# A change to a kernel

A Trainium2 kernel in raw Bass. Each change is traced through the code before it is run; then its result is given, and at the end why.

## The inputs

The reference program's inputs, by name, type and shape:

~~~text
x: float32 [3125, 256]
src: int32 [50000]
dst: int32 [50000]
edge_type_8: int32 [50000]
node_type_4: int32 [3125]
L0_gnn_Wk: float32 [4, 256, 256]
L0_gnn_bk: float32 [4, 256]
L0_gnn_Wq: float32 [4, 256, 256]
L0_gnn_bq: float32 [4, 256]
L0_gnn_Wv: float32 [4, 256, 256]
L0_gnn_bv: float32 [4, 256]
L0_gnn_Wa: float32 [4, 256, 256]
L0_gnn_ba: float32 [4, 256]
L0_gnn_rel_att: float32 [8, 8, 32, 32]
L0_gnn_rel_msg: float32 [8, 8, 32, 32]
L0_gnn_rel_pri: float32 [8, 8]
L0_gnn_skip: float32 [4]
L0_ffn_Wr: float32 [256, 8]
L0_ffn_br: float32 [8]
L0_ffn_ln_g: float32 [8, 256]
L0_ffn_ln_b: float32 [8, 256]
L0_ffn_W1: float32 [8, 256, 1024]
L0_ffn_b1: float32 [8, 1024]
L0_ffn_W2: float32 [8, 1024, 256]
L0_ffn_b2: float32 [8, 256]
L1_gnn_W1: float32 [256, 256]
L1_gnn_b1: float32 [256]
L1_gnn_W2: float32 [256, 256]
L1_gnn_b2: float32 [256]
L1_gnn_W_ih: float32 [768, 256]
L1_gnn_b_ih: float32 [768]
L1_gnn_W_hh: float32 [768, 256]
L1_gnn_b_hh: float32 [768]
L1_ffn_W_gat: float32 [256, 16]
L1_ffn_att_src: float32 [4, 4]
L1_ffn_att_dst: float32 [4, 4]
L1_ffn_b_gat: float32 [16]
L1_ffn_ln_gamma: float32 [16]
L1_ffn_ln_beta: float32 [16]
L1_ffn_W1: float32 [4, 256, 512]
L1_ffn_b1: float32 [4, 512]
L1_ffn_W2: float32 [4, 512, 256]
L1_ffn_b2: float32 [4, 256]
L1_ffn_edge_index: int32 [2, 32768]
~~~

## The kernel

This version passes the check below. Parts that the changes do not touch are left out, as marked.

~~~python
from contextlib import ExitStack, contextmanager
import numpy as np
import concourse.bass as bass
import concourse.mybir as mybir
F32 = mybir.dt.float32
BF16 = mybir.dt.bfloat16
I32 = mybir.dt.int32
U16 = mybir.dt.uint16
ALU = mybir.AluOpType
ACT = mybir.ActivationFunctionType
AX = mybir.AxisListType.X
P = 128
# ... lines 13 to 18 left out
SLOTS = 8
HALF = SLOTS // 2
# ... lines 21 to 27 left out
    def __init__(self, eng, sem, base=0):
        self.eng, self.sem, self.base, self.n = eng, sem, base, 0
# ... lines 30 to 34 left out
    def step(self, ins):
        self.inc(ins)
        self.wait()
def peeled(eng, n, body):
    body(0, True, n == 1)
    if n > 2:
        with eng.Fori(1, n - 1, 1) as i:
            body(i, False, False)
    if n > 1:
        body(n - 1, False, True)
def led(eng, n, body):
    body(0, True)
    if n > 1:
        with eng.Fori(1, n, 1) as i:
            body(i, False)
# ... lines 50 to 62 left out
    used = []
    def sem(name):
        used.append(g.nc.alloc_semaphore(name))
        return used[-1]
    with ExitStack() as scope, g.nc.Block() as block:
        g.shared, g.block, g.scope, outer, g.sem = True, block, scope, g.sem, sem
        yield
    g.shared, g.sem = False, outer
# ... lines 71 to 80 left out
    g.count_f = g.sb("count_f", [P, 256])
# ... lines 82 to 85 left out
    counted = g.sem("counted")
    converted = g.sem("converted")
    block = g.block
# ... lines 89 to 104 left out
    def _(dve):
        dve.wait_ge(counted, 1)
        dve.tensor_copy(g.count_f[:, :], count_i[:, :]).then_inc(converted, 1)
        dve.tensor_copy(g.count_bf[:, :], count_i[:, :]).then_inc(converted, 1)
        dve.wait_ge(converted, 2)
# ... lines 110 to 115 left out
    ctx = g.scope
    def sb(name, shape, dt=F32):
        return ctx.enter_context(nc.sbuf_tensor(f"{tag}_{name}", shape, dt))
# ... lines 119 to 121 left out
    hot = sb("hot", [P, 2, lanes, digits], BF16)
# ... lines 123 to 128 left out
    tiles = (digits - 1) // per_tile if per_tile else 1
# ... lines 130 to 147 left out
    padded = g.sem(f"{tag}_padded")
# ... lines 149 to 151 left out
    block = g.block
    @block.sync
    def _(sp):
        sp.dma_start(words[:, :], words_in).then_inc(loaded, 16)
        sp.wait_ge(filled, 1)
        sp.dma_start(out_dram.rearrange("(p c) o -> p (c o)", p=P), fill[:, :]).then_inc(padded, 16)
        sp.wait_ge(padded, 16)
    @block.vector
    def _(dve):
        ch = Chain(dve, dchain)
# ... lines 162 to 219 left out
        ch.step(dve.scalar_tensor_tensor(out=t0[:, :], in0=t1[:, :], scalar=float(out_chunks), in1=t0[:, :],
                                         op0=ALU.mult, op1=ALU.add))
# ... lines 222 to 248 left out
    def _(pool):
        pool.memset(fill[:, :], PAD_WORD).then_inc(filled, 1)
@phase
def scatter_words(g, tag, words, place_at, out_dram, chunks):
    ctx = g.scope
    at = ctx.enter_context(g.nc.sbuf_tensor(f"{tag}_at", [P, SLOTS], I32))
    what = ctx.enter_context(g.nc.sbuf_tensor(f"{tag}_what", [P, SLOTS], I32))
    staged = g.sem(f"{tag}_staged")
    scattered = [g.sem(f"{tag}_scattered{b}") for b in range(SLOTS)]
    block = g.block
# ... lines 259 to 303 left out
def pack_typed(g, e, src, dst, etype):
# ... lines 305 to 308 left out
    ctx = g.scope
    def sb(name):
        return ctx.enter_context(nc.sbuf_tensor(f"{e.tag}_{name}", [P, e.raw_chunks], I32))
# ... lines 312 to 315 left out
    block = g.block
    @block.sync
    def _(sp):
        sp.wait_ge(blank, 3)
        for to, of in ((s, src), (d, dst), (t, etype)):
            sp.dma_start(to[0:rows, :], of.rearrange("(p c) -> p c", p=rows)).then_inc(loaded, 16)
# ... lines 322 to 327 left out
        ch = Chain(dve, chain)
# ... lines 329 to 334 left out
def pack_looped(g, e, edge_index):
# ... lines 336 to 339 left out
    ctx = g.scope
    def sb(name):
        return ctx.enter_context(nc.sbuf_tensor(f"{e.tag}_{name}", [P, e.raw_chunks], I32))
# ... lines 343 to 347 left out
    block = g.block
    @block.sync
    def _(sp):
        sp.wait_ge(blank, 2)
        for to, k in ((s, 0), (d, 1)):
            sp.dma_start(to[:, 0:cols], edge_index[k, :].rearrange("(p c) -> p c", p=P)).then_inc(loaded, 16)
    @block.gpsimd
    def _(pool):
        pool.wait_ge(blank, 2)
        for x in (s, d):
            pool.iota(x[:, cols:cols + g.tiles], pattern=[[1, g.tiles]], base=0,
                      channel_multiplier=g.tiles).then_inc(looped, 1)
# ... lines 360 to 365 left out
        ch = Chain(dve, chain)
        ch.step(dve.tensor_scalar(d[:, :], d[:, :], NODE_BITS, None, ALU.logical_shift_left))
        ch.step(dve.tensor_tensor(e.packed[:, :], s[:, :], d[:, :], ALU.bitwise_or))
def make_graph(g, tag, edges, raw_chunks, typed):
# ... lines 370 to 372 left out
    used = (edges + g.tiles * (P - 1)) // P
    heads_step = 2 * SLOTS if typed else 4 * SLOTS
    e.chunks = cdiv(used, heads_step) * heads_step
# ... lines 376 to 381 left out
def build(nc, ins, out):
    nodes, dim = ins["x"].shape
    g = Program()
    g.shared = False
    g.nc, g.nodes, g.dim, g.tiles = nc, nodes, dim, cdiv(nodes, P)
    with ExitStack() as ctx:
        g.sb = lambda name, shape, dt=F32: ctx.enter_context(nc.sbuf_tensor(name, shape, dt))
        g.sem = lambda name: ctx.enter_context(nc.semaphore(name))
        g.passed = {nc.vector.engine: g.sem("passed_dve"), nc.gpsimd.engine: g.sem("passed_pool"),
                    nc.scalar.engine: g.sem("passed_act"), nc.tensor.engine: g.sem("passed_pe")}
        make_constants(g)
        hgt = make_graph(g, "hgt", ins["src"].shape[0], 400, True)
        gat = make_graph(g, "gat", ins["L1_ffn_edge_index"].shape[1] + g.tiles * P, 288, False)
        build_rest(g, ins, out, hgt, gat)
# ... lines 396 to 402 stand in the diff
    e.keep_b = g.sb(f"{e.tag}_keep_b", [P, n])
    e.tile = g.sb(f"{e.tag}_tile", [1, n], I32)
@phase
def derive_edges(g, e):
# ... lines 407 to 409 left out
    ctx = g.scope
    def sb(name):
        return ctx.enter_context(nc.sbuf_tensor(f"{e.tag}_{name}", [P, n], I32))
    w, before, after, dst, t0 = sb("w"), sb("before"), sb("after"), sb("dsts"), sb("dt0")
# ... lines 414 to 417 left out
    block = g.block
    @block.sync
    def _(sp):
        sp.dma_start(w[:, :], words[:, 0:n]).then_inc(loaded, 16)
        sp.wait_ge(blank, 2)
        sp.dma_start(before[1:P, :], words[0:P - 1, 0:n]).then_inc(loaded, 16)
        sp.dma_start(before[0:1, 1:n], words[P - 1:P, 0:n - 1]).then_inc(loaded, 16)
        sp.dma_start(after[0:P - 1, :], words[1:P, 0:n]).then_inc(loaded, 16)
        sp.dma_start(after[P - 1:P, 0:n - 1], words[0:1, 1:n]).then_inc(loaded, 16)
    @block.vector
    def _(dve):
# ... lines 429 to 431 left out
        ch = Chain(dve, chain)
        ch.inc(dve.tensor_scalar(e.src_row[:, :], w[:, :], NODE_MASK, None, ALU.bitwise_and))
        ch.inc(dve.tensor_scalar(dst[:, :], w[:, :], NODE_BITS, NODE_MASK, ALU.logical_shift_right,
# ... lines 435 to 437 left out
        ch.wait()
        ch.inc(dve.tensor_tensor(e.keep_f[:, :], w[:, :], before[:, :], ALU.is_equal))
        ch.inc(dve.tensor_tensor(e.keep_b[:, :], w[:, :], after[:, :], ALU.is_equal))
        if e.typed:
# ... lines 442 to 448 stand in the diff
        ch.step(dve.tensor_scalar(t0[:, :], dst[:, :], 7, None, ALU.logical_shift_right))
        ch.step(dve.tensor_scalar(e.tile[:, :], t0[0:1, :], float(g.tiles - 1), None, ALU.min))
@phase
def load_nodes(g, x, to):
    nc = g.nc
# ... lines 454 to 456 left out
    block = g.block
    @block.vector
    def _(dve):
        dve.memset(to[:, whole:g.tiles, :], 0.0).then_inc(blank, 1)
    @block.sync
    def _(sp):
        sp.dma_start(to[:, 0:whole, :], x[0:whole * P, :].rearrange("(t p) d -> p t d", p=P)).then_inc(loaded, 16)
        sp.wait_ge(blank, 1)
        sp.dma_start(to[0:g.nodes - whole * P, whole, :], x[whole * P:g.nodes, :]).then_inc(loaded, 16)
        sp.wait_ge(loaded, 32)
@phase
def layernorm(g, tag, src, dst):
    nc = g.nc
    tiles = g.tiles
    ctx = g.scope
    def sb(name, shape):
        return ctx.enter_context(nc.sbuf_tensor(f"{tag}_{name}", shape, F32))
    stats = sb("stats", [P, tiles, 6])
    mean, diff, var, std, rstd = (sb(n, [P, tiles, 1]) for n in ("mean", "diff", "var", "std", "rstd"))
    counted = g.sem(f"{tag}_stats")
# ... lines 477 to 480 left out
    block = g.block
    @block.vector
    def _(dve):
        with dve.Fori(0, tiles, 1) as t:
            dve.bn_stats(stats[:, bass.ds(t, 1), :], src[:, bass.ds(t, 1), :]).then_inc(counted, 1)
        dve.wait_ge(counted, tiles)
        ch = Chain(dve, chain)
# ... lines 488 to 492 left out
        ch.step(dve.scalar_tensor_tensor(out=diff[:, :, :], in0=diff[:, :, :], scalar=0.25,
                                         in1=diff[:, :, :], op0=ALU.mult, op1=ALU.mult))
        ch.step(dve.scalar_tensor_tensor(out=var[:, :, :], in0=var[:, :, :], scalar=1.0 / g.dim,
                                         in1=diff[:, :, :], op0=ALU.mult, op1=ALU.add))
# ... lines 497 to 505 left out
    def _(act):
        act.wait_ge(var_ready, 1)
        act.activation(std[:, :, :], var[:, :, :], ACT.Sqrt).then_inc(std_ready, 1)
# ... lines 509 to 513 left out
    ctx = g.scope
# ... lines 515 to 517 left out
    block = g.block
    @block.sync
    def _(sp):
        sp.wait_ge(blank, 1)
        with nc.allow_non_contiguous_dma("one word per node"):
            sp.dma_start(kind[:, 0:whole], node_type[0:whole * P].rearrange("(t p) -> p t", p=P)).then_inc(
                loaded, 16)
            sp.dma_start(kind[0:g.nodes - whole * P, whole:whole + 1],
                         node_type[whole * P:g.nodes].rearrange("(p o) -> p o", o=1)).then_inc(loaded, 16)
    @block.vector
    def _(dve):
        dve.memset(kind[:, :], 0).then_inc(blank, 1)
        dve.wait_ge(loaded, 32)
        dve.tensor_tensor(type_hot[:, :, :], kind[:, :].unsqueeze(2).to_broadcast(shape),
                          g.count_f[:, 0:types].unsqueeze(1).to_broadcast(shape),
                          ALU.is_equal).then_inc(made, 1)
        dve.wait_ge(made, 1)
@phase
def hgt_project(g, ins, y, type_hot, q, k_table, v_table):
    nc = g.nc
    types, dim, _ = ins["L0_gnn_Wk"].shape
    rels, heads, dk, _ = ins["L0_gnn_rel_att"].shape
    halves = dim // P
    hh = heads // halves
    wide = 3 * dim
    ctx = g.scope
    def sb(name, shape, dt=F32):
        return ctx.enter_context(nc.sbuf_tensor(f"hp_{name}", shape, dt))
# ... lines 546 to 552 left out
    hot = sb("hot", [P, types])
# ... lines 554 to 572 left out
    block = g.block
    @block.sync
    def _(sp):
# ... lines 576 to 584 left out
        for n, m in enumerate((ins["L0_gnn_rel_att"], ins["L0_gnn_rel_msg"])):
            for h in range(heads):
                at = h % hh * dk
                sp.dma_start(rel[at:at + dk, n, h // hh, :, at:at + dk],
                             m[:, h].rearrange("r d e -> d r e")).then_inc(s["rel_loaded"], 16)
        def body(t, first):
            sp.wait_ge(s["rel_even"], t * (steps // 2) + steps // 2)
            sp.wait_ge(s["rel_odd"], t * (steps // 2) + steps // 2)
            for n, table in enumerate((k_table, v_table)):
                sp.dma_start(table.rearrange("(r n) d -> n r d", r=rels)[bass.ds(t * P, P), :, :],
                             kr[:, n, :, :]).then_inc(s["kv_stored"], 16)
# ... lines 596 to 602 left out
        ch = Chain(dve, s["chain"])
# ... lines 604 to 652 left out
    def _(pe):
        pe.wait_ge(s["rel_ready"], 1)
        def body(t, first):
# ... lines 656 to 664 left out
            for c0, c1 in ((0, 512), (512, wide)):
                pe.matmul(p_qkv[:, c0:c1], hot_t[:, :], bias[:, c0:c1], start=True, stop=False)
                for k in range(types):
                    for h in range(halves):
                        last = k == types - 1 and h == halves - 1
# ... lines 670 to 688 left out
def gather_rows(pool, g, chunks, sources, staged, used, stage_base=0, used_base=0):
    k = len(sources)
    def body(i, first):
        for h in range(2):
            if not first:
                gate(pool, g, used, i * SLOTS + (used_base + (h + 1) * HALF - SLOTS))
            for rows, stage, _, _, _ in sources:
                pool.tensor_copy(stage[:, h * HALF:(h + 1) * HALF].bitcast(U16),
                                 rows[:, bass.ds(i * SLOTS + h * HALF, HALF)].bitcast(U16)).then_inc(staged, 1)
            gate(pool, g, staged, i * (2 * k) + (stage_base + (h + 1) * k))
            for b in range(h * HALF, (h + 1) * HALF):
                for _, stage, table, slots, gathered in sources:
                    pool.indirect_dma_start(
# ... lines 702 to 707 stand in the diff
    hot = ctx.enter_context(g.nc.sbuf_tensor(f"{tag}_hot", [P, deep, P], F32))
    hot_t = ctx.enter_context(g.nc.sbuf_tensor(f"{tag}_hot_t", [P, deep, P], F32))
    p_hot = ctx.enter_context(g.nc.psum_tensor(f"{tag}_p_hot", [P, 2, 512], F32))
    p_rows = ctx.enter_context(g.nc.psum_tensor(f"{tag}_p_rows", [P, 2, 512], F32))
    hot_made, turned, copied, found = (g.sem(f"{tag}_{k}") for k in ("hot_made", "turned", "copied", "found"))
    def make_hot(dve, c, k, first):
        if not (first and k < deep):
            dve.wait_ge(turned, c + (1 - deep))
        dve.tensor_scalar(hot[:, k % deep, :], g.count_f[:, 0:P], e.local[:, bass.ds(c, 1)], None,
                          ALU.is_equal).then_inc(hot_made, 1)
    def turn(pe, c, k, first):
        pe.wait_ge(hot_made, c + 1)
        if not (first and k < 2):
            pe.wait_ge(copied, c - 1)
        pe.transpose(p_hot[:, k % 2, 0:P], hot[:, k % deep, :], g.ident[:, :]).then_inc(turned, 1)
    def copy(act, c, k, first):
        act.wait_ge(turned, c + 1)
# ... lines 725 to 732 stand in the diff
        pe.matmul(p_rows[:, k % 2:k % 2 + 1, 0:width], hot_t[:, k % deep, :], values[:, bass.ds(tile, 1), :],
                  start=True, stop=True).then_inc(found, 1)
    return make_hot, turn, copy, find, found, p_rows
def ahead(step, eng, c, b, lead, first, last):
    for n in (range(lead + 1) if first and b == 0 else (lead,)):
        if not (last and b + n >= SLOTS):
            step(eng, c + n, b + n, first)
@phase
def hgt_scores(g, e, q, k_table, att):
    nc = g.nc
    heads = att.shape[2]
    dk = g.dim // heads
    ctx = g.scope
# ... lines 746 to 748 left out
    staged, used, scored = g.sem("hs_staged"), g.sem("hs_used"), g.sem("hs_scored")
    got = [g.sem(f"hs_got{b}") for b in range(SLOTS)]
    make_hot, turn, copy, find, found, p_rows = dst_rows(g, "hq", e, q, g.dim)
    loops = e.chunks // SLOTS
    block = g.block
    @block.gpsimd
    def _(pool):
        led(pool, loops, gather_rows(pool, g, e.chunks, [(e.table_row, key_rows, k_table, keys, got)], staged, used))
    @block.vector
    def _(dve):
        def body(i, first, last):
            for b in range(SLOTS):
                c = i * SLOTS + b
                ahead(make_hot, dve, c, b, 3, first, last)
                dve.wait_ge(got[b], i * 16 + 16)
                dve.wait_ge(found, c + 1)
                if not (first and b < 2):
                    dve.wait_ge(scored, c - 1)
                dve.tensor_tensor(prod[:, b % 2, :], keys[:, b, :], p_rows[:, b % 2, 0:g.dim],
                                  ALU.mult).then_inc(used, 1)
                if not (first and b == 0):
                    total(c - 1, (b - 1) % 2)
        def total(c, b):
            gate(dve, g, used, c + 1)
            dve.tensor_reduce(att[:, bass.ds(c, 1), :].rearrange("p o h -> p (o h)"),
                              prod[:, b, :].rearrange("p (h d) -> p h d", d=dk), AX,
                              ALU.add).then_inc(scored, 1)
        peeled(dve, loops, body)
        total(e.chunks - 1, 1)
        dve.wait_ge(scored, e.chunks)
    @block.scalar
    def _(act):
        def body(i, first):
            for b in range(SLOTS):
                copy(act, i * SLOTS + b, b, first)
        led(act, loops, body)
    @block.tensor
    def _(pe):
        def body(i, first, last):
# ... lines 788 to 794 stand in the diff
    nc = g.nc
    heads = att.shape[2]
    pieces = P // heads
    groups = e.chunks // pieces
    length = groups * P
    tag = f"{e.tag}_sm"
    ctx = g.scope
    def sb(name, shape):
        return ctx.enter_context(nc.sbuf_tensor(f"{tag}_{name}", shape, F32))
# ... lines 804 to 815 left out
    p_rows = ctx.enter_context(nc.psum_tensor(f"{tag}_p_rows", [P, 512], F32))
# ... lines 817 to 826 left out
    block = g.block
    @block.vector
    def _(dve):
# ... lines 830 to 838 left out
        ch = Chain(dve, s["chain"])
        ch.inc(dve.tensor_reduce(least_f[:, :], keep_f, AX, ALU.min))
        ch.step(dve.tensor_reduce(least_b[:, :], keep_b, AX, ALU.min))
        turn = [0]
        def scan_pieces(data0, data1, op0, op1, least, neutral, back):
# ... lines 844 to 861 left out
            to = row_init[:, :].rearrange("o (h c) -> o h c", h=heads)
# ... lines 863 to 907 left out
    def _(pe):
        def turn_body(i, first):
            pe.wait_ge(s["staged"], i * 3 + 3)
# ... lines 911 to 933 left out
def hgt_sum(g, e, v_table, att, sums):
    nc = g.nc
    heads = att.shape[2]
    dk = g.dim // heads
    wide = g.dim + 1
    ctx = g.scope
    def sb(name, shape, dt=F32):
        return ctx.enter_context(nc.sbuf_tensor(f"ha_{name}", shape, dt))
# ... lines 942 to 949 stand in the diff
    got = [g.sem(f"ha_got{b}") for b in range(SLOTS)]
    n = e.chunks
    block = g.block
    @block.gpsimd
    def _(pool):
        led(pool, n // SLOTS, gather_rows(pool, g, n, [(e.table_row, value_rows, v_table, values, got)],
                                          staged, used))
    @block.vector
    def _(dve):
# ... lines 959 to 1000 stand in the diff
def hgt_update(g, ins, sums, y, type_hot, nodes_x):
    nc = g.nc
    types, dim, _ = ins["L0_gnn_Wa"].shape
    halves = dim // P
    ctx = g.scope
    def sb(name, shape, dt=F32):
        return ctx.enter_context(nc.sbuf_tensor(f"hu_{name}", shape, dt))
# ... lines 1008 to 1015 left out
    hot = sb("hot", [P, types])
# ... lines 1017 to 1025 left out
    block = g.block
    @block.sync
    def _(sp):
        for t in range(types):
            sp.dma_start(w[:, t, :, :], ins["L0_gnn_Wa"][t].rearrange("(h p) n -> p h n", p=P)).then_inc(
                s["loaded"], 16)
        sp.dma_start(bias[:, :], ins["L0_gnn_ba"]).then_inc(s["loaded"], 16)
        sp.dma_start(skip[:, :], ins["L0_gnn_skip"].rearrange("(o t) -> o t", o=1).to_broadcast(
            [P, types])).then_inc(s["loaded"], 16)
# ... lines 1035 to 1038 left out
        def body(t, first):
            act.wait_ge(s["xt_done"], t + 1)
            if not first:
                act.wait_ge(s["out_done"], t)
            act.copy(xt[:, :, :], p_xt[:, :, :]).then_inc(s["xt_copied"], 1)
            act.copy(hot_t[:, :], p_hot[:, 0:P]).then_inc(s["xt_copied"], 1)
# ... lines 1045 to 1047 left out
        ch = Chain(dve, s["chain"])
# ... lines 1049 to 1100 left out
    ctx = g.scope
    def sb(name, shape):
        return ctx.enter_context(nc.sbuf_tensor(f"{tag}_{name}", shape, F32))
# ... lines 1104 to 1112 left out
    block = g.block
    @block.sync
    def _(sp):
        if n:
            sp.dma_start(w[:, :, :], weight.rearrange("(h p) n -> p h n", p=P)).then_inc(s["loaded"], 16)
            if bias is not None:
                sp.dma_start(b_row[:, :], bias.rearrange("(o n) -> o n", o=1)).then_inc(s["loaded"], 16)
# ... lines 1120 to 1138 left out
            dve.wait_ge(s["kept"], g.tiles)
# ... lines 1140 to 1181 left out
    ctx = g.scope
    def sb(name, width=n):
        return ctx.enter_context(nc.sbuf_tensor(f"{tag}_{name}", [P, g.tiles, width], F32))
    rest, is_top, pick = sb("rest"), sb("is_top"), [sb("pick0"), sb("pick1")]
    top, which = [sb("top0", 1), sb("top1", 1)], sb("which", 1)
    gap, ratio, first_w, second_w = sb("gap", 1), sb("ratio", 1), sb("first_w", 1), sb("second_w", 1)
    chain, gap_ready, ratio_ready = g.sem(f"{tag}_chain"), g.sem(f"{tag}_gap"), g.sem(f"{tag}_ratio")
    block = g.block
    @block.vector
    def _(dve):
        ch = Chain(dve, chain)
# ... lines 1193 to 1217 left out
    def _(act):
        act.wait_ge(gap_ready, 1)
        act.activation(ratio[:, :, :], gap[:, :, :], ACT.Exp).then_inc(ratio_ready, 1)
# ... lines 1221 to 1223 left out
    count, dim, hidden = w1.shape
# ... lines 1225 to 1227 left out
    wide = span * P
    cut = wide // 2
    assert groups * span == g.tiles and count % 2 == 0
    ctx = g.scope
    def sb(name, shape):
        return ctx.enter_context(nc.sbuf_tensor(f"{tag}_{name}", shape, F32))
# ... lines 1234 to 1251 left out
    block = g.block
# ... lines 1253 to 1263 left out
                    sp.wait_ge(s["added"], x * g.tiles - g.tiles)
# ... lines 1265 to 1296 left out
        dve.wait_ge(s["added"], count * g.tiles)
    @block.scalar
    def _(act):
        def body(n, gr, b, i, first):
            for m in range(parts):
                act.wait_ge(s["hid_done"], n * parts + (m + 1))
                if m == 0 and not first:
                    act.wait_ge(s["out_done"], n * span)
                act.activation(hid[:, m, :].rearrange("p (k c) -> p k c", k=2), p_hid[:, m % 2, :, 0:cut],
                               ACT.Gelu, bias=b1_sb[:, b, m:m + 1]).then_inc(s["hid_ready"], 1)
# ... lines 1307 to 1338 left out
def gated_graph(g, ins, e, state, steps, h_table):
    nc = g.nc
    dim, halves, tiles = g.dim, g.dim // P, g.tiles
    span = 5
    groups = tiles // span
    wide = span * P
    cut = wide // 2
    ends = 2 * groups
    loops = e.chunks // SLOTS
# ... lines 1348 to 1350 left out
    ctx = g.scope
    def sb(name, shape, dt=F32):
        return ctx.enter_context(nc.sbuf_tensor(f"gg_{name}", shape, dt))
# ... lines 1354 to 1364 left out
    hot = sb("hot", [P, SLOTS, P])
# ... lines 1366 to 1376 left out
    got = [g.sem(f"gg_got{b}") for b in range(SLOTS)]
    per_round = 4
    block = g.block
    @block.sync
    def _(sp):
        at = 0
# ... lines 1383 to 1397 left out
    def _(pool):
        with pool.Fori(0, steps, 1) as step:
            gate(pool, g, s["h_stored"], step * (groups * 16) + groups * 16)
            led(pool, loops, gather_rows(pool, g, e.chunks, [(e.src_row, row_ids, h_table, rows, got)],
                                         s["staged"], s["used"], step * (2 * loops), step * e.chunks))
# ... lines 1403 to 1508 left out
    def _(dve):
# ... lines 1510 to 1519 left out
        def add(i_c, tile, b, first, step):
            c = step * e.chunks + i_c
            dve.wait_ge(s["used"], c + 1)
            if not first:
                dve.wait_ge(s["added"], c)
            to = message[:, :, bass.ds(tile * P, P)]
# ... lines 1526 to 1533 stand in the diff
            for h in range(2):
# ... lines 1535 to 1544 stand in the diff
            q = step * ends + n
            now = bass.ds(n * cut, cut)
            per = 4
            for k in range(halves):
                dve.wait_ge(s["gates_made"], (q * halves + k) * 2 + 2)
# ... lines 1550 to 1563 left out
        with dve.Fori(0, steps, 1) as step:
# ... lines 1565 to 1570 left out
            dve.wait_ge(s["added"], step * e.chunks + e.chunks)
# ... lines 1572 to 1574 left out
def add_turned(g, tag, turned, nodes_x):
    nc = g.nc
    halves = g.dim // P
    ctx = g.scope
    stage = ctx.enter_context(nc.sbuf_tensor(f"{tag}_stage", [P, halves, P], F32))
    p_back = ctx.enter_context(nc.psum_tensor(f"{tag}_p_back", [P, 1, 512], F32))
    staged, turn_done, added = g.sem(f"{tag}_staged"), g.sem(f"{tag}_turn_done"), g.sem(f"{tag}_added")
    block = g.block
    @block.vector
    def _(dve):
        def body(t, first):
            if not first:
                dve.wait_ge(turn_done, t)
            dve.tensor_scalar(stage[:, :, :], turned[:, :, bass.ds(t * P, P)], 1.0, None,
                              ALU.mult).then_inc(staged, 1)
            dve.wait_ge(turn_done, t + 1)
            row = nodes_x[:, bass.ds(t, 1), :]
            dve.tensor_tensor(row, row, p_back[:, :, 0:g.dim], ALU.add).then_inc(added, 1)
        led(dve, g.tiles, body)
        dve.wait_ge(added, g.tiles)
    @block.tensor
    def _(pe):
        def body(t, first):
            pe.wait_ge(staged, t + 1)
            if not first:
                pe.wait_ge(added, t)
            for h in range(halves):
                mm = pe.transpose(p_back[:, 0, h * P:(h + 1) * P], stage[:, h, :], g.ident[:, :])
# ... lines 1603 to 1609 stand in the diff
    ctx = g.scope
    def sb(name, shape):
        return ctx.enter_context(nc.sbuf_tensor(f"gt_{name}", shape, F32))
# ... lines 1613 to 1619 stand in the diff
    @block.sync
    def _(sp):
        for k, v in enumerate((ins["L1_ffn_att_src"], ins["L1_ffn_att_dst"])):
            sp.dma_start(a[:, k, :], v.rearrange("(o h) x -> o (h x)", o=1).to_broadcast([P, n])).then_inc(
# ... lines 1624 to 1631 stand in the diff
        dve.wait_ge(loaded, 32)
        ch.step(dve.tensor_copy(from_row[:, :, 0:n], feats[:, :, :]))
        for k, to in enumerate((from_row[:, :, n:n + heads], to_row[:, :, :])):
            ch.step(dve.tensor_tensor(prod[:, :, :], feats[:, :, :],
                                      a[:, k, :].unsqueeze(1).to_broadcast([P, g.tiles, n]), ALU.mult))
            ch.step(dve.tensor_reduce(to, prod[:, :, :].rearrange("p t (h x) -> p t h x", h=heads), AX,
# ... lines 1638 to 1690 stand in the diff
    def _(dve):
        by_head = edge_feats[:, :, :].rearrange("p c (h x) -> p (c h) x", h=heads)
        dve.tensor_tensor(by_head, by_head, att[:, :, :].rearrange("p c h -> p (c h)").unsqueeze(2)
# ... lines 1694 to 1717 stand in the diff
        pe.wait_ge(weighed, 2)
# ... lines 1719 to 1728 stand in the diff
def gat_router(g, ins, sums, scores):
    nc = g.nc
    heads, per = ins["L1_ffn_att_src"].shape
    n = heads * per
    shape = [P, g.tiles, n]
    ctx = g.scope
    def sb(name, s):
        return ctx.enter_context(nc.sbuf_tensor(f"gr_{name}", s, F32))
# ... lines 1737 to 1740 left out
    block = g.block
    @block.sync
    def _(sp):
        for k, v in enumerate((ins["L1_ffn_b_gat"], ins["L1_ffn_ln_gamma"], ins["L1_ffn_ln_beta"])):
            sp.dma_start(par[:, k, :], v.rearrange("(o n) -> o n", o=1).to_broadcast([P, n])).then_inc(
                loaded, 16)
    @block.vector
    def _(dve):
        ch = Chain(dve, chain)
# ... lines 1750 to 1769 left out
    def _(act):
        act.wait_ge(var_ready, 1)
        act.activation(std[:, :, :], var[:, :, :], ACT.Sqrt).then_inc(std_ready, 1)
@phase
def store_nodes(g, nodes_x, out):
    nc = g.nc
    whole = g.nodes // P
    stored = g.sem("out_stored")
    block = g.block
    @block.sync
    def _(sp):
        sp.dma_start(out[0:whole * P, :].rearrange("(t p) d -> p t d", p=P), nodes_x[:, 0:whole, :]).then_inc(
            stored, 16)
        sp.dma_start(out[whole * P:g.nodes, :], nodes_x[0:g.nodes - whole * P, whole, :]).then_inc(stored, 16)
        sp.wait_ge(stored, 32)
def build_rest(g, ins, out, hgt, gat):
    nc = g.nc
    padded = g.tiles * P
    halves = g.dim // P
    rels, heads = ins["L0_gnn_rel_pri"].shape
    types = ins["L0_gnn_skip"].shape[0]
    def table(name, shape):
        return nc.dram_tensor(name, shape, F32).ap()
    k_table, v_table = table("k_table", [rels * padded, g.dim]), table("v_table", [rels * padded, g.dim])
# ... lines 1794 to 1800 stand in the diff
        return own.enter_context(nc.sbuf_tensor(name, shape, F32))
    edge_memory(g, hgt)
    edge_memory(g, gat)
    with ExitStack() as own:
        for e in (hgt, gat):
            e.packed, e.words, e.place = (
                own.enter_context(nc.sbuf_tensor(f"{e.tag}_{name}", [P, e.raw_chunks], I32))
# ... lines 1808 to 1831 left out
        att = scoped(own, "att0", [P, hgt.chunks, heads])
        hgt_scores(g, hgt, q, k_table, att)
        segment_softmax(g, hgt, att, 0.0)
        sums = scoped(own, "sums0", [P, g.tiles, g.dim + 1])
# ... lines 1836 to 1851 left out
    with ExitStack() as own:
        state = scoped(own, "state", [P, halves, padded])
        with ExitStack() as inner:
            y = scoped(inner, "y2", node_shape)
            layernorm(g, "ln3", x, y)
            turn_nodes(g, "t1", y, state, None, None, None)
        gated_graph(g, ins, hgt, state, 6, h_table)
        add_turned(g, "at", state, x)
    derive_edges(g, gat)
    with ExitStack() as own:
# ... lines 1862 to 1879 stand in the diff
            top2_gates(g, "g1", scores, gates)
        experts(g, "e1", turned, gates, x, ins["L1_ffn_W1"], ins["L1_ffn_b1"], ins["L1_ffn_W2"], ins["L1_ffn_b2"], None, None)
    store_nodes(g, x, out)
_INS = ['x', 'src', 'dst', 'edge_type_8', 'node_type_4', 'L0_gnn_Wk', 'L0_gnn_bk', 'L0_gnn_Wq', 'L0_gnn_bq',
# ... lines 1884 to 1889 left out
_OUTS = [((3125, 256), 'float32')]
def kernel(**inputs):
# ... lines 1892 to 1896 left out
    arrays, ins, outs = {}, {}, []
    for name in _INS:
        a = _np.ascontiguousarray(inputs[name])
        arrays[f"in_{name}_dram"] = a
        ins[name] = nc.dram_tensor(f"in_{name}_dram", a.shape, _mybir.dt.from_np(a.dtype), kind="ExternalInput").ap()
    for i, (shape, dtype) in enumerate(_OUTS):
        dt = _mybir.dt.from_np(_np.dtype(dtype))
        outs.append(nc.dram_tensor(f"out_{i}_dram", shape, dt, kind="ExternalOutput").ap())
    build(nc, ins, outs[0])
    r = _run(nc, [arrays], core_ids=[0])
    got = tuple(r.results[0][f"out_{i}_dram"] for i in range(len(_OUTS)))
    return got[0]
~~~

## The check

Each version is built for the chip and then run in the instruction-level simulator with its race detector on. The run must end, and the outputs must be finite and agree with the reference within bounds. A version can fail by a data race, a semaphore race, a deadlock, NaN or inf, wrong values, a read of memory that it has not written, or a refusal by the build. The simulator fills memory that was never written with NaN and refuses most reads of bytes that still belong to an earlier tile. The race detector takes semaphore waits and drains, with what follows from them, as order. Queue order serves between TensorE's matmuls and transposes, except in the row-tile case below; on another engine it does not order a compute instruction's write after an earlier compute instruction's read, whatever the distance. It also counts as data races, when nothing orders them, two engines on one PSUM bank and 32-partition quadrant, reads included; two matmuls from different row tiles of one tiling mode into one bank and quadrant; and two Pool instructions in which different Q7 cores both read or both write the same 16 partitions, the cores being counted from each operand's start partition. A wait on an engine's compute instruction covers its earlier compute instructions. Most reads of SBUF or PSUM bytes last written under another tensor's name are refused, padding included.

## Change 1, to the kernel above

~~~diff
--- before.py
+++ after.py
@@ -396,7 +396,6 @@
 def edge_memory(g, e):
     n = e.chunks
     e.src_row = g.sb(f"{e.tag}_src_row", [P, n], I32)
-    e.dst_row = g.sb(f"{e.tag}_dst_row", [P, n], I32)
     e.table_row = g.sb(f"{e.tag}_table_row", [P, n], I32) if e.typed else e.src_row
     e.local = g.sb(f"{e.tag}_local", [P, n])
     e.keep_f = g.sb(f"{e.tag}_keep_f", [P, n])
@@ -442,7 +441,6 @@
             ch.step(dve.tensor_scalar(t0[:, :], w[:, :], NODE_BITS, None, ALU.logical_shift_right))
             ch.step(dve.scalar_tensor_tensor(out=e.table_row[:, :], in0=t0[:, :], scalar=float(g.tiles * P),
                                              in1=e.src_row[:, :], op0=ALU.mult, op1=ALU.add))
-        ch.step(dve.tensor_scalar(e.dst_row[:, :], dst[:, :], float(g.tiles * P - 1), None, ALU.min))
         ch.step(dve.tensor_scalar(far[:, :], dst[:, :], float(g.tiles * P), 1024.0, ALU.is_ge, ALU.mult))
         ch.step(dve.tensor_scalar(t0[:, :], dst[:, :], P - 1, None, ALU.bitwise_and))
         ch.step(dve.tensor_tensor(e.local[:, :], t0[:, :], far[:, :], ALU.add))
@@ -702,6 +700,12 @@
                         out=slots[:, b, :], out_offset=None, in_=table,
                         in_offset=bass.IndirectOffsetOnAxis(ap=stage[:, b:b + 1], axis=0)).then_inc(gathered[b], 16)
     return body
+def load_tiles(g, engine, e, c):
+    return g.nc.values_load_multi_w_load_instructions(e.tile[0:1, bass.ds(c, HALF)], engines=[engine], min_val=0,
+                                                      max_val=g.tiles - 1)[1]
+def batch_hot(dve, g, e, c, hot):
+    return dve.tensor_tensor(hot, g.count_f[:, 0:P].unsqueeze(1).to_broadcast([P, HALF, P]),
+                             e.local[:, bass.ds(c, HALF)].unsqueeze(2).to_broadcast([P, HALF, P]), ALU.is_equal)
 def dst_rows(g, tag, e, values, width):
     deep = 4
     ctx = g.scope
@@ -725,8 +729,7 @@
         if not (first and k < deep):
             act.wait_ge(found, c + (1 - deep))
         act.copy(hot_t[:, k % deep, :], p_hot[:, k % 2, 0:P]).then_inc(copied, 1)
-    def find(pe, c, k, first, read):
-        tile = pe.value_load(e.tile[0:1, bass.ds(c, 1)], min_val=0, max_val=g.tiles - 1)
+    def find(pe, tile, c, k, first, read):
         pe.wait_ge(copied, c + 1)
         if not (first and k < 2):
             pe.wait_ge(read, c - 1)
@@ -788,7 +791,9 @@
             for b in range(SLOTS):
                 c = i * SLOTS + b
                 ahead(turn, pe, c, b, 2, first, last)
-                find(pe, c, b, first, used)
+                if b % HALF == 0:
+                    tiles = load_tiles(g, mybir.EngineType.PE, e, c)
+                find(pe, tiles[b % HALF], c, b, first, used)
         peeled(pe, loops, body)
 @phase
 def segment_softmax(g, e, att, tiny):
@@ -942,8 +947,8 @@
     values = sb("values", [P, SLOTS, g.dim])
     value_rows = sb("value_rows", [P, SLOTS], I32)
     begins = sb("begins", [P, e.chunks])
-    hot = sb("hot", [P, 2, P])
-    weighted = sb("weighted", [P, 2, wide])
+    hot = sb("hot", [P, SLOTS, P])
+    weighted = sb("weighted", [P, SLOTS, wide])
     p_sum = ctx.enter_context(nc.psum_tensor("ha_p_sum", [P, 2, 512], F32))
     staged, used, hot_made, counted = g.sem("ha_staged"), g.sem("ha_used"), g.sem("ha_hot"), g.sem("ha_counted")
     summed, added, begun = g.sem("ha_summed"), g.sem("ha_added"), g.sem("ha_begun")
@@ -959,42 +964,46 @@
         dve.tensor_scalar(begins[:, :], e.keep_f[:, :], -1.0, 1.0, ALU.mult, ALU.add).then_inc(begun, 1)
         dve.memset(sums[:, :, :], 0.0).then_inc(begun, 1)
         dve.wait_ge(begun, 2)
-        def add(c, b, first):
-            tile = dve.value_load(e.tile[0:1, bass.ds(c, 1)], min_val=0, max_val=g.tiles - 1)
-            dve.wait_ge(summed, c + 1)
-            if not first:
-                dve.wait_ge(added, c)
-            to = sums[:, bass.ds(tile, 1), :]
-            dve.tensor_tensor(to, to, p_sum[:, b:b + 1, 0:wide], ALU.add).then_inc(added, 1)
+        def add_batch(c, first):
+            at = load_tiles(g, mybir.EngineType.DVE, e, c)
+            for b in range(HALF):
+                dve.wait_ge(summed, c + (b + 1))
+                if not (first and b == 0):
+                    dve.wait_ge(added, c + b)
+                to = sums[:, bass.ds(at[b], 1), :]
+                dve.tensor_tensor(to, to, p_sum[:, b % 2:b % 2 + 1, 0:wide], ALU.add).then_inc(added, 1)
         def body(i, first):
-            for b in range(SLOTS):
-                c = i * SLOTS + b
-                if not (first and b < 2):
-                    dve.wait_ge(summed, c - 1)
-                dve.tensor_scalar(hot[:, b % 2, :], g.count_f[:, 0:P], e.local[:, bass.ds(c, 1)], None,
-                                  ALU.is_equal).then_inc(hot_made, 1)
-                dve.tensor_scalar(weighted[:, b % 2, g.dim:wide], begins[:, bass.ds(c, 1)], 1.0, None,
-                                  ALU.mult).then_inc(counted, 1)
-                dve.wait_ge(got[b], i * 16 + 16)
-                dve.tensor_tensor(weighted[:, b % 2, 0:g.dim].rearrange("p (h d) -> p h d", d=dk),
-                                  values[:, b, :].rearrange("p (h d) -> p h d", d=dk),
-                                  att[:, bass.ds(c, 1), :].rearrange("p o h -> p (o h)").unsqueeze(2)
-                                  .to_broadcast([P, heads, dk]), ALU.mult).then_inc(used, 1)
-                if not (first and b == 0):
-                    add(c - 1, (b - 1) % 2, first and b == 1)
+            for h in range(2):
+                c = i * SLOTS + h * HALF
+                slots = slice(h * HALF, (h + 1) * HALF)
+                if not first:
+                    dve.wait_ge(summed, c - HALF)
+                batch_hot(dve, g, e, c, hot[:, slots, :]).then_inc(hot_made, 1)
+                dve.tensor_scalar(weighted[:, slots, g.dim:wide], begins[:, bass.ds(c, HALF)].unsqueeze(2), 1.0,
+                                  None, ALU.mult).then_inc(counted, 1)
+                for b in range(h * HALF, (h + 1) * HALF):
+                    dve.wait_ge(got[b], i * 16 + 16)
+                    dve.tensor_tensor(weighted[:, b, 0:g.dim].rearrange("p (h d) -> p h d", d=dk),
+                                      values[:, b, :].rearrange("p (h d) -> p h d", d=dk),
+                                      att[:, bass.ds(i * SLOTS + b, 1), :].rearrange("p o h -> p (o h)")
+                                      .unsqueeze(2).to_broadcast([P, heads, dk]), ALU.mult).then_inc(used, 1)
+                if not (first and h == 0):
+                    add_batch(c - HALF, first and h == 1)
         led(dve, n // SLOTS, body)
-        add(n - 1, 1, False)
+        add_batch(n - HALF, False)
         dve.wait_ge(added, n)
     @block.tensor
     def _(pe):
         def body(i, first):
             for b in range(SLOTS):
                 c = i * SLOTS + b
-                for ready in (hot_made, counted, used):
-                    pe.wait_ge(ready, c + 1)
+                if b % HALF == 0:
+                    for ready in (hot_made, counted):
+                        pe.wait_ge(ready, i * 2 + (b // HALF + 1))
+                pe.wait_ge(used, c + 1)
                 if not (first and b < 2):
                     pe.wait_ge(added, c - 1)
-                pe.matmul(p_sum[:, b % 2, 0:wide], hot[:, b % 2, :], weighted[:, b % 2, :],
+                pe.matmul(p_sum[:, b % 2, 0:wide], hot[:, b, :], weighted[:, b, :],
                           start=True, stop=True).then_inc(summed, 1)
         led(pe, n // SLOTS, body)
 @phase
@@ -1526,8 +1535,7 @@
             dve.tensor_tensor(to, to, p_msg[:, b, 0:halves * P].rearrange("p (h n) -> p h n", h=halves),
                               ALU.add).then_inc(s["added"], 1)
         def add_batch(i_c, first, step):
-            _, at = nc.values_load_multi_w_load_instructions(
-                e.tile[0:1, bass.ds(i_c, HALF)], engines=[mybir.EngineType.DVE], min_val=0, max_val=tiles - 1)
+            at = load_tiles(g, mybir.EngineType.DVE, e, i_c)
             for b in range(HALF):
                 add(i_c + b, at[b], b % 2, first and b == 0, step)
         def sum_edges(i, first, step):
@@ -1535,10 +1543,7 @@
                 i_c = i * SLOTS + h * HALF
                 if not first:
                     dve.wait_ge(s["used"], step * e.chunks + (i_c - HALF))
-                dve.tensor_tensor(hot[:, h * HALF:(h + 1) * HALF, :],
-                                  g.count_f[:, 0:P].unsqueeze(1).to_broadcast([P, HALF, P]),
-                                  e.local[:, bass.ds(i_c, HALF)].unsqueeze(2).to_broadcast([P, HALF, P]),
-                                  ALU.is_equal).then_inc(s["hot_made"], 1)
+                batch_hot(dve, g, e, i_c, hot[:, h * HALF:(h + 1) * HALF, :]).then_inc(s["hot_made"], 1)
                 if not (first and h == 0):
                     add_batch(i_c - HALF, first and h == 1, step)
         def gru(n, first, step):
@@ -1603,7 +1608,7 @@
             mm.then_inc(turn_done, 1)
         led(pe, g.tiles, body)
 @phase
-def gat_tables(g, ins, feats, src_table, dst_table):
+def gat_tables(g, ins, feats, src_table, to_row):
     nc = g.nc
     heads, per = ins["L1_ffn_att_src"].shape
     n = heads * per
@@ -1613,7 +1618,6 @@
     a = sb("a", [P, 2, n])
     prod = sb("prod", [P, g.tiles, n])
     from_row = sb("from_row", [P, g.tiles, n + heads])
-    to_row = sb("to_row", [P, g.tiles, heads])
     loaded, chain, stored = g.sem("gt_loaded"), g.sem("gt_chain"), g.sem("gt_stored")
     ready = g.sem("gt_ready")
     block = g.block
@@ -1624,8 +1628,7 @@
                 loaded, 16)
         sp.wait_ge(ready, 1)
         sp.dma_start(src_table.rearrange("(t p) d -> p t d", p=P), from_row[:, :, :]).then_inc(stored, 16)
-        sp.dma_start(dst_table.rearrange("(t p) d -> p t d", p=P), to_row[:, :, :]).then_inc(stored, 16)
-        sp.wait_ge(stored, 32)
+        sp.wait_ge(stored, 16)
     @block.vector
     def _(dve):
         ch = Chain(dve, chain)
@@ -1638,53 +1641,72 @@
                                       ALU.add))
         dve.sem_inc(ready, 1)
 @phase
-def gat_scores(g, e, src_table, dst_table, edge_feats, att):
+def gat_scores(g, e, src_table, to_row, edge_feats, att):
     nc = g.nc
     heads = att.shape[2]
     n = edge_feats.shape[2]
     ctx = g.scope
     def sb(name, shape, dt=F32):
         return ctx.enter_context(nc.sbuf_tensor(f"gs_{name}", shape, dt))
-    from_rows, to_rows = sb("from_rows", [P, SLOTS, n + heads]), sb("to_rows", [P, SLOTS, heads])
-    from_ids, to_ids = sb("from_ids", [P, SLOTS], I32), sb("to_ids", [P, SLOTS], I32)
-    both = sb("both", [P, 2, HALF, heads])
-    staged, used, summed, scored = g.sem("gs_staged"), g.sem("gs_used"), g.sem("gs_summed"), g.sem("gs_scored")
+    from_rows = sb("from_rows", [P, SLOTS, n + heads])
+    from_ids = sb("from_ids", [P, SLOTS], I32)
+    both = sb("both", [P, SLOTS, heads])
+    staged, used, kept, scored = g.sem("gs_staged"), g.sem("gs_used"), g.sem("gs_kept"), g.sem("gs_scored")
     got_from = [g.sem(f"gs_from{b}") for b in range(SLOTS)]
-    got_to = [g.sem(f"gs_to{b}") for b in range(SLOTS)]
+    make_hot, turn, copy, find, found, p_rows = dst_rows(g, "gd", e, to_row, heads)
+    loops = e.chunks // SLOTS
     block = g.block
     @block.gpsimd
     def _(pool):
-        led(pool, e.chunks // SLOTS,
-            gather_rows(pool, g, e.chunks, [(e.src_row, from_ids, src_table, from_rows, got_from),
-                                            (e.dst_row, to_ids, dst_table, to_rows, got_to)], staged, used))
-    @block.vector
-    def _(dve):
+        led(pool, loops, gather_rows(pool, g, e.chunks, [(e.src_row, from_ids, src_table, from_rows, got_from)],
+                                     staged, kept))
+    @block.vector
+    def _(dve):
+        def body(i, first, last):
+            for b in range(SLOTS):
+                c = i * SLOTS + b
+                ahead(make_hot, dve, c, b, 3, first, last)
+                dve.wait_ge(got_from[b], i * 16 + 16)
+                dve.wait_ge(found, c + 1)
+                if not first and b % HALF == 0:
+                    dve.wait_ge(scored, i * 2 + (b // HALF - 1))
+                dve.tensor_tensor(both[:, b, :], from_rows[:, b, n:n + heads], p_rows[:, b % 2, 0:heads],
+                                  ALU.add).then_inc(used, 1)
+                if b % HALF == HALF - 1:
+                    slots = slice(b + 1 - HALF, b + 1)
+                    at = bass.ds(i * SLOTS + (b + 1 - HALF), HALF)
+                    dve.tensor_scalar(edge_feats[:, at, :], from_rows[:, slots, 0:n], 1.0, None,
+                                      ALU.mult).then_inc(kept, HALF)
+                    dve.wait_ge(used, c + 1)
+                    dve.scalar_tensor_tensor(out=att[:, at, :], in0=both[:, slots, :], scalar=0.2,
+                                             in1=both[:, slots, :], op0=ALU.mult, op1=ALU.max).then_inc(scored, 1)
+        peeled(dve, loops, body)
+        dve.wait_ge(scored, 2 * loops)
+        dve.wait_ge(kept, e.chunks)
+    @block.scalar
+    def _(act):
         def body(i, first):
-            for h in range(2):
-                at = bass.ds(i * SLOTS + h * HALF, HALF)
-                slots = slice(h * HALF, (h + 1) * HALF)
-                for b in range(h * HALF, (h + 1) * HALF):
-                    dve.wait_ge(got_from[b], i * 16 + 16)
-                    dve.wait_ge(got_to[b], i * 16 + 16)
-                dve.tensor_scalar(edge_feats[:, at, :], from_rows[:, slots, 0:n], 1.0, None,
-                                  ALU.mult).then_inc(used, HALF // 2)
-                if not first:
-                    dve.wait_ge(scored, i * 2 + (h - 1))
-                dve.tensor_tensor(both[:, h, :, :], from_rows[:, slots, n:n + heads], to_rows[:, slots, :],
-                                  ALU.add).then_inc(used, HALF // 2)
-                dve.wait_ge(used, i * SLOTS + (h + 1) * HALF)
-                dve.scalar_tensor_tensor(out=att[:, at, :], in0=both[:, h, :, :], scalar=0.2,
-                                         in1=both[:, h, :, :], op0=ALU.mult, op1=ALU.max).then_inc(scored, 1)
-        led(dve, e.chunks // SLOTS, body)
-        dve.wait_ge(scored, 2 * (e.chunks // SLOTS))
+            for b in range(SLOTS):
+                copy(act, i * SLOTS + b, b, first)
+        led(act, loops, body)
+    @block.tensor
+    def _(pe):
+        def body(i, first, last):
+            for b in range(SLOTS):
+                c = i * SLOTS + b
+                ahead(turn, pe, c, b, 2, first, last)
+                if b % HALF == 0:
+                    tiles = load_tiles(g, mybir.EngineType.PE, e, c)
+                find(pe, tiles[b % HALF], c, b, first, used)
+        peeled(pe, loops, body)
 @phase
 def gat_sum(g, e, edge_feats, att, sums):
     nc = g.nc
     heads = att.shape[2]
     n = edge_feats.shape[2]
     ctx = g.scope
-    hot = ctx.enter_context(nc.sbuf_tensor("gu_hot", [P, 2, P], F32))
-    p_sum = ctx.enter_context(nc.psum_tensor("gu_p_sum", [P, 2, 512], F32))
+    hot = ctx.enter_context(nc.sbuf_tensor("gu_hot", [P, SLOTS, P], F32))
+    p_sum = ctx.enter_context(nc.psum_tensor("gu_p_sum", [P, SLOTS, 512], F32))
     weighed, hot_made, summed, added = g.sem("gu_weighed"), g.sem("gu_hot_made"), g.sem("gu_summed"), g.sem("gu_added")
     block = g.block
     @block.vector
@@ -1694,24 +1716,25 @@
                           .to_broadcast([P, e.chunks * heads, n // heads]), ALU.mult).then_inc(weighed, 1)
         dve.memset(sums[:, :, :], 0.0).then_inc(weighed, 1)
         dve.wait_ge(weighed, 2)
-        def add(c, b, first):
-            tile = dve.value_load(e.tile[0:1, bass.ds(c, 1)], min_val=0, max_val=g.tiles - 1)
-            dve.wait_ge(summed, c + 1)
-            if not first:
-                dve.wait_ge(added, c)
-            to = sums[:, bass.ds(tile, 1), :]
-            dve.tensor_tensor(to, to, p_sum[:, b:b + 1, 0:n], ALU.add).then_inc(added, 1)
+        def add_batch(c, h, first):
+            at = load_tiles(g, mybir.EngineType.DVE, e, c)
+            for b in range(HALF):
+                dve.wait_ge(summed, c + (b + 1))
+                if not (first and b == 0):
+                    dve.wait_ge(added, c + b)
+                to = sums[:, bass.ds(at[b], 1), :]
+                bank = h * HALF + b
+                dve.tensor_tensor(to, to, p_sum[:, bank:bank + 1, 0:n], ALU.add).then_inc(added, 1)
         def body(i, first):
-            for b in range(SLOTS):
-                c = i * SLOTS + b
-                if not (first and b < 2):
-                    dve.wait_ge(summed, c - 1)
-                dve.tensor_scalar(hot[:, b % 2, :], g.count_f[:, 0:P], e.local[:, bass.ds(c, 1)], None,
-                                  ALU.is_equal).then_inc(hot_made, 1)
-                if not (first and b == 0):
-                    add(c - 1, (b - 1) % 2, first and b == 1)
+            for h in range(2):
+                c = i * SLOTS + h * HALF
+                if not first:
+                    dve.wait_ge(summed, c - HALF)
+                batch_hot(dve, g, e, c, hot[:, h * HALF:(h + 1) * HALF, :]).then_inc(hot_made, 1)
+                if not (first and h == 0):
+                    add_batch(c - HALF, 1 - h, first and h == 1)
         led(dve, e.chunks // SLOTS, body)
-        add(e.chunks - 1, 1, False)
+        add_batch(e.chunks - HALF, 1, False)
         dve.wait_ge(added, e.chunks)
     @block.tensor
     def _(pe):
@@ -1719,10 +1742,11 @@
         def body(i, first):
             for b in range(SLOTS):
                 c = i * SLOTS + b
-                pe.wait_ge(hot_made, c + 1)
-                if not (first and b < 2):
-                    pe.wait_ge(added, c - 1)
-                pe.matmul(p_sum[:, b % 2:b % 2 + 1, 0:n], hot[:, b % 2, :], edge_feats[:, bass.ds(c, 1), :],
+                if b % HALF == 0:
+                    pe.wait_ge(hot_made, i * 2 + (b // HALF + 1))
+                    if not first:
+                        pe.wait_ge(added, c - HALF)
+                pe.matmul(p_sum[:, b:b + 1, 0:n], hot[:, b, :], edge_feats[:, bass.ds(c, 1), :],
                           start=True, stop=True).then_inc(summed, 1)
         led(pe, e.chunks // SLOTS, body)
 @phase
@@ -1794,7 +1818,7 @@
     h_table = table("h_table", [padded, g.dim])
     n_gat = ins["L1_ffn_W_gat"].shape[1]
     gat_heads = ins["L1_ffn_att_src"].shape[0]
-    src_table, dst_table = table("src_table", [padded, n_gat + gat_heads]), table("dst_table", [padded, gat_heads])
+    src_table = table("src_table", [padded, n_gat + gat_heads])
     node_shape = [P, g.tiles, g.dim]
     x = g.sb("nodes", node_shape)
     def scoped(own, name, shape):
@@ -1862,18 +1886,19 @@
         turned = scoped(own, "turned1", [P, halves, padded])
         count = ins["L1_ffn_W1"].shape[0]
         gates = scoped(own, "gates1", [P, g.tiles, count])
+        to_row = scoped(own, "to_row", [P, g.tiles, gat_heads])
         with ExitStack() as inner:
             y = scoped(inner, "y3", node_shape)
             feats = scoped(inner, "feats", [P, g.tiles, n_gat])
             layernorm(g, "ln4", x, y)
             turn_nodes(g, "t2", y, turned, ins["L1_ffn_W_gat"], None, feats)
-            gat_tables(g, ins, feats, src_table, dst_table)
+            gat_tables(g, ins, feats, src_table, to_row)
         with ExitStack() as inner:
             att = scoped(inner, "att1", [P, gat.chunks, gat_heads])
             edge_feats = scoped(inner, "edge_feats", [P, gat.chunks, n_gat])
             sums = scoped(inner, "sums1", [P, g.tiles, n_gat])
             scores = scoped(inner, "scores", [P, g.tiles, count])
-            gat_scores(g, gat, src_table, dst_table, edge_feats, att)
+            gat_scores(g, gat, src_table, to_row, edge_feats, att)
             segment_softmax(g, gat, att, 1e-16)
             gat_sum(g, gat, edge_feats, att, sums)
             gat_router(g, ins, sums, scores)
~~~

### Trace

1. The hunks, in order.
 - `edge_memory` and `derive_edges`: `e.dst_row` and the one `ch.step` that filled it go.
 - New helpers: `load_tiles` (four tile numbers in one load) and `batch_hot` (four one-hots in one instruction).
 - `dst_rows.find` takes `tile` as an argument. `hgt_scores` loads four tiles on PE when `b % HALF == 0`.
 - `hgt_sum`: `hot` and `weighted` grow from 2 to 8 slots. `hot_made` and `counted` rise once per half, and adds are made four at a time. `p_sum` stays at 2 banks.
 - `gated_graph`: uses the helpers, with the same operands.
 - `gat_tables`: `to_row` becomes the caller's SBUF tensor, and `dst_table` and its DMA go.
 - `gat_scores`: the second gather is replaced by `dst_rows(g, "gd", e, to_row, heads)`, with a new semaphore `kept`, 8 slots in `both`, and new scalar and tensor streams.
 - `gat_sum`: `hot` has 8 slots and `p_sum` 8 banks, with batched adds.
 - `build_rest`: `to_row` is allocated in `own`.

2. `derive_edges`. The removed step read `dst` and wrote `dst_row`. Does its lost wait matter? The next step reads `dst`, which was written before `ch.wait()`, and writes `far`. `ch.step` then waits for the whole chain before `local` reads `t0` and `far`. `Chain` counts its own increments. The line that makes `far` is left out, so nothing is concluded about its storage. The only printed consumer of `e.dst_row` was the old `gat_scores`, which no longer names it.

3. `hgt_scores` on PE. At b=0, c=8i, the load covers tiles c..c+3 and `tiles[0..3]` serve b=0..3; at b=4 the load covers c+4..c+7. The highest column read is 8(loops-1)+7 = chunks-1, inside `e.tile` [1, n]. `gated_graph` built the same call with four values for DVE. Register count: eight `value_load` calls per body formerly, two calls of four now, so 24 over the three peeled bodies either way. `gat_scores` adds another 24 on PE; the allocator's handling is not printed.

4. `hgt_sum`, DVE side, batch k at c=4k. For i=0 no `summed` wait is made before the slots are written, and halves 0 and 1 use slots 0..3 and 4..7 fresh. At i=1, h=0, c=8: `dve.wait_ge(summed, c - HALF)` is `summed >= 4`, so chunks 0..3, the last readers of slots 0..3, are finished. At h=1, c=12, the value is 8 and chunks 4..7 are finished. That protects both `hot` and `weighted`, including the `0:g.dim` part written later in the half. The operand `begins[:, bass.ds(c, HALF)].unsqueeze(2)` is [P,4,1], against an output of [P,4,1].

5. `hgt_sum`, PE side. `pe.wait_ge(ready, i * 2 + (b // HALF + 1))` at i=1, b=4 asks for 4, reached when the fourth half is made. `used >= c+1` covers the weighted values slot by slot. Bank b%2 was last filled by chunk c-2, and `added >= c-1` says that it was added.
 Can two banks deadlock against adds in fours? At k=1, DVE makes batch 1, then enters `add_batch(0)`. PE has done chunks 0 and 1; chunk 2 waits `added >= 1`. DVE waits `summed >= 1`, adds, and frees bank 0; PE does chunk 2, and so on. Batch 1's PE waits need `added >= 3` at c=4, which the same `add_batch` supplies. For k=2, `summed >= 4` was already met inside `add_batch(0)`. The tail `add_batch(n - HALF, False)` drains the last four. No cycle.

6. Read-modify-write on `sums`: `added >= c+b` precedes each add except the very first, so two adds to one tile are ordered. Gather reuse: pool's gate asks at i=1, h=0 for `used >= 4`, which is chunks 0..3 multiplied. Closed.

7. Space in `hgt_sum`: `hot` gains 6·512 = 3072 bytes and `weighted` 6·257·4 = 6168 bytes per partition, less two `dst_row` tensors. The full total cannot be formed, since many allocations are left out. The named large ones (`nodes` 25·256·4 = 25600, `sums0` 25700, `values` 8192) leave plenty below the roughly 208 KiB the Trainium skill's SBUF page gives, but that is no proof.

8. `to_row`. It is written by `ch.step(dve.tensor_reduce(to, ...))` over `to_row[:, :, :]` in all 25 tiles, under the name later read. The step waits before `ready` rises. It lives in `own`, which outlasts the inner scopes. With one DMA left, `sp.wait_ge(stored, 16)` is exactly its increment.

9. `gat_scores`, values. `hot` is [edge, local]; its transpose is [local, edge] and is the stationary operand. The moving operand `to_row[:, ds(tile,1), :]` is [P,1,heads] and the output is [P,1,heads], giving each edge its destination's row. Is one tile per chunk true for the gat graph? `gat_sum` already adds a whole chunk into one `e.tile`, so the layout supports it. Padding has `local` raised by 1024, so its one-hot is zero and its score finite; its row in `gat_sum` is zero too, so the changed padding score never reaches a sum.

10. `gat_scores`, hand-offs. At i=0, b=0, DVE makes hots 0..3, PE turns 0..2, ACT copies 0 and 1, and PE finds chunk 0. Turn 2 waits `copied >= 1`, which ACT supplies. Find c waits `used >= c-1`: the bank's last reader c-2 is done. DVE reads bank c%2 after `found >= c+1`. Make_hot c+3 waits `turned >= c`, and PE at c-1 has already turned c+1. On the last body, `b + n >= SLOTS` skips steps beyond the end. No cycle and no shared bank.

11. `both` and `from_rows`. At i=1, b=0: `scored >= 1`, half 0 of loop 0 read; b=4: `scored >= 2`. `used >= c+1` comes before the maximum reads `both`.
 Is it a fault that pool's gate now watches `kept` while the additions signal `used`? `kept` rises by 4 per half, on an instruction issued after that half's four additions on the same DVE, and a wait on a compute instruction covers its engine's earlier compute instructions. At i=1, h=0 pool needs 4, i.e. half 0 finished. The stage ids are safe too, because DVE met all four `got_from` counts before that increment. Final count: 2·loops·4 = chunks, matching `dve.wait_ge(kept, e.chunks)`.
 The addition has one PSUM input and one SBUF input, which the PSUM page permits on VectorE.

12. `gat_sum`. Eight slots of 512 fp32 fill exactly 8·2 KiB = 16 KiB of PSUM. Is another PSUM tensor live? `dst_rows` takes its banks in `g.scope`, the printed call is not inside a sharing context, and the persistent helper `g.sb` is SBUF only.
 PE at i=1, b=0, c=8 waits `added >= 4`: banks 0..3, from chunks 0..3, are emptied. At b=4, `added >= 8`. DVE at h=0 adds the previous loop's banks 4..7 (`1 - h` = 1), and at h=1 banks 0..3; the tail uses half 1. `hot` reuse waits `summed >= 4` at c=8. DVE at batch k has added batch k-2 before it waits for batch k-1, so PE can always advance.

13. Weighing. Every printed count closes. The riskiest new access is the gather overwriting `from_rows` behind `kept`; `ch`-free DVE issue order plus `.then_inc(kept, HALF)`, placed after the four additions, closes it. What remains is unseen: total SBUF, register handling on PE, and `far`'s storage. The forecast is that the version passes.

Verdict before the run: it passes the check (chance of passing: 83 in 100).

### Result

The version passed the check.

## Why change 1 passed

A near version failed with a data race:

~~~text
RaceCondition: Single-core race (core 0)
WRITE(gs_from_rows) without proper synchronization with prior op READ(gs_from_rows) which is DVE instruction #8851, but this WRITE is only synchronized with DVE instructions through #8850. The current op is SDMA packets on SWDGE queue 0 (qPoolDynamic) engines 0,1,2,3,4,5,6,7,8,9,10,11,12,13,14,15 (#4712 on engine 0).
[cut]
~~~

From that version to this one:

~~~diff
--- before.py
+++ after.py
@@ -397,5 +397,4 @@
     n = e.chunks
     e.src_row = g.sb(f"{e.tag}_src_row", [P, n], I32)
-    e.dst_row = g.sb(f"{e.tag}_dst_row", [P, n], I32)
     e.table_row = g.sb(f"{e.tag}_table_row", [P, n], I32) if e.typed else e.src_row
     e.local = g.sb(f"{e.tag}_local", [P, n])
@@ -443,5 +442,4 @@
             ch.step(dve.scalar_tensor_tensor(out=e.table_row[:, :], in0=t0[:, :], scalar=float(g.tiles * P),
                                              in1=e.src_row[:, :], op0=ALU.mult, op1=ALU.add))
-        ch.step(dve.tensor_scalar(e.dst_row[:, :], dst[:, :], float(g.tiles * P - 1), None, ALU.min))
         ch.step(dve.tensor_scalar(far[:, :], dst[:, :], float(g.tiles * P), 1024.0, ALU.is_ge, ALU.mult))
         ch.step(dve.tensor_scalar(t0[:, :], dst[:, :], P - 1, None, ALU.bitwise_and))
@@ -1662,5 +1660,5 @@
     def _(pool):
         led(pool, loops, gather_rows(pool, g, e.chunks, [(e.src_row, from_ids, src_table, from_rows, got_from)],
-                                     staged, used))
+                                     staged, kept))
     @block.vector
     def _(dve):
@@ -1679,5 +1677,5 @@
                     at = bass.ds(i * SLOTS + (b + 1 - HALF), HALF)
                     dve.tensor_scalar(edge_feats[:, at, :], from_rows[:, slots, 0:n], 1.0, None,
-                                      ALU.mult).then_inc(kept, 1)
+                                      ALU.mult).then_inc(kept, HALF)
                     dve.wait_ge(used, c + 1)
                     dve.scalar_tensor_tensor(out=att[:, at, :], in0=both[:, slots, :], scalar=0.2,
@@ -1685,5 +1683,5 @@
         peeled(dve, loops, body)
         dve.wait_ge(scored, 2 * loops)
-        dve.wait_ge(kept, 2 * loops)
+        dve.wait_ge(kept, e.chunks)
     @block.scalar
     def _(act):
@@ -1821,5 +1819,5 @@
     n_gat = ins["L1_ffn_W_gat"].shape[1]
     gat_heads = ins["L1_ffn_att_src"].shape[0]
-    src_table, dst_table = table("src_table", [padded, n_gat + gat_heads]), table("dst_table", [padded, gat_heads])
+    src_table = table("src_table", [padded, n_gat + gat_heads])
     node_shape = [P, g.tiles, g.dim]
     x = g.sb("nodes", node_shape)
~~~

The easiest place to break was the reuse of `from_rows` in `gat_scores`. Two DVE streams read each half of it: four `dve.tensor_tensor(both[:, b, :], from_rows[:, b, n:n + heads], ...)` that raise `used`, and after them one `dve.tensor_scalar(edge_feats[:, at, :], from_rows[:, slots, 0:n], ...)` that raises `kept`.

The gather overwrites those slots once `gate(pool, g, used, i * SLOTS + (used_base + (h + 1) * HALF - SLOTS))` is met. Here that parameter is `kept`, raised by `HALF` per half. At i=1, h=0 the gate asks for 4, so half 0's copy has finished; by the check's rule, a wait on a compute instruction covers its engine's earlier compute instructions, so the four additions have finished too.

The near version passed `used` to the gate. Its count of 4 is met by the fourth addition, and the copy issued next is not covered. The message fits: the gather's write to `gs_from_rows` is ordered through DVE #8850 but not against the read in #8851. These are likely the half's last addition and the copy. The increment changed from 1 to `HALF` because the gate counts chunks, and the closing wait became `e.chunks` to match.

On a chip. No chip run of this version is shown, and a pass in the simulator leaves that open.

The trace in hindsight. Step 11 decided it: it asked whether gating on `kept` covers both readers, and its counts hold (4 per half, 2·loops·4 = chunks).

Step 5 is false in "Batch 1's PE waits need `added >= 3` at c=4, which the same `add_batch` supplies": that is right for c=4, but chunks 5, 6 and 7 need `added >= 4`, 5 and 6. `add_batch(0)` supplies only 4, so chunks 6 and 7 wait for the next `add_batch`, whose first two adds give 5 and 6. There is still no cycle.

Step 3's register doubt, step 7's space doubt and step 2's left-out `far` line were left open; the pass settles them for the build and simulator.

To carry over. When a gather's buffer has several readers on one engine, check that the wait gating its refill covers the last of them, and that each increment matches the units in which the gate counts.
